# A change to a kernel

A Trainium2 kernel in Tile. Each change is traced through the code before it is run; then its result is given, and at the end why.

## The inputs

From the reference program:

~~~python
kernel_name = 'mk_xattn_ffn_d2_seqx_r8_7acc7f'
~~~

The reference program's inputs, by name, type and shape:

~~~text
x: float32 [8, 256, 128]
ctx_1024: float32 [8, 256, 128]
mask_Bx16xS2_ik1: int32 [8, 16, 256]
L0_xattn_Wq: float32 [128, 128]
L0_xattn_bq: float32 [128]
L0_xattn_Wk: float32 [128, 128]
L0_xattn_bk: float32 [128]
L0_xattn_Wv: float32 [128, 128]
L0_xattn_bv: float32 [128]
L0_ffn_W_router: float32 [128, 8]
L0_ffn_b_router: float32 [8]
L0_ffn_W1: float32 [8, 128, 512]
L0_ffn_b1: float32 [8, 512]
L0_ffn_W2: float32 [8, 512, 128]
L0_ffn_b2: float32 [8, 128]
L1_xattn_w_q: float32 [1024, 128]
L1_xattn_w_k: float32 [1024, 128]
L1_xattn_w_v: float32 [1024, 128]
L1_xattn_w_o: float32 [128, 1024]
L1_ffn_W_gate: float32 [128, 8]
L1_ffn_Wg: float32 [8, 128, 352]
L1_ffn_Wu: float32 [8, 128, 352]
L1_ffn_Wd: float32 [8, 352, 128]
~~~

## The kernel

This version passes the check below.

~~~python
import math
from contextlib import ExitStack
import concourse.bass as bass
import concourse.tile as tile
from concourse import mybir
from concourse.bass import ts
from concourse.masks import make_identity
from concourse._compat import with_exitstack
F32 = mybir.dt.float32
I32 = mybir.dt.int32
BF16 = mybir.dt.bfloat16
AF = mybir.ActivationFunctionType
ALU = mybir.AluOpType
AX = mybir.AxisListType
P = 128
B = 8
S = 256
QT = S // P
D = 128
H = 16
DK0 = 8
DK1 = 64
E = 8
FF0 = 512
FF1 = 352
G = 512
GT = G // P
NG = B * S // G
T = B * S
NT = T // P
NJ = (2 * T + E * (P - 1)) // P
ROW = D + 2
XT = T + P
NX = E * XT + E * P
NEG = -1.0e9
HUGE = 1.0e30
HH = H // 2
NS = QT * HH
LAG = 15
NC = H * DK1 // P
NU = NC // 2
NPART = 3
R_MASK = NPART * NPART * DK0
R_MAX = R_MASK + 2
R_ALL = R_MAX + NPART
VP = 32
EPS = 1e-5
CH0 = [(c * P, P) for c in range(FF0 // P)]
CH1 = [(c, min(P, FF1 - c)) for c in range(0, FF1, P)]
@with_exitstack
def kernel_body(
    ctx: ExitStack,
    tc: tile.TileContext,
    x: bass.AP,
    ctxT: bass.AP,
    hash_k: bass.AP,
    hash_q: bass.AP,
    wq0: bass.AP,
    wk0: bass.AP,
    bq0: bass.AP,
    bk0: bass.AP,
    wv0: bass.AP,
    bv0: bass.AP,
    wr0: bass.AP,
    br0: bass.AP,
    w1: bass.AP,
    b1: bass.AP,
    w2: bass.AP,
    b2: bass.AP,
    wq1: bass.AP,
    wk1: bass.AP,
    wv1: bass.AP,
    wo1: bass.AP,
    wr1: bass.AP,
    wg: bass.AP,
    wu: bass.AP,
    wd: bass.AP,
    out: bass.AP,
):
    nc = tc.nc
    cst = ctx.enter_context(tc.tile_pool(name="cst", bufs=1))
    kv = ctx.enter_context(tc.tile_pool(name="kv", bufs=2))
    wk = ctx.enter_context(tc.tile_pool(name="wk", bufs=2))
    sm = ctx.enter_context(tc.tile_pool(name="sm", bufs=2))
    dp = ctx.enter_context(tc.tile_pool(name="dp", bufs=3, space=bass.MemoryType.DRAM))
    dr = ctx.enter_context(tc.tile_pool(name="dr", bufs=1, space=bass.MemoryType.DRAM))
    ps = ctx.enter_context(tc.tile_pool(name="ps", bufs=2, space=bass.MemoryType.PSUM))
    ET = mybir.EngineType
    ctx.enter_context(tc.manual_schedule(engines={ET.PE, ET.Activation, ET.DVE, ET.SP}))
    def bank(tag, name, dt=F32):
        return ps.tile([P, 512 * 4 // mybir.dt.size(dt)], dt, tag=tag, name=name, bufs=1 if tag in ("pv", "y") else 2)
    writes = {}
    def after(dma, key):
        for w in writes.get(key, ()):
            tc.add_manual_dep(
                dma.ins, w.ins.name,
                mybir.DependencyInfo(mybir.DependencyClass.Sync, mybir.DependencyReason.DATA),
                reason="rows by index",
            )
        return dma
    def free(key, dma):
        tc.declare_no_dep(dma.ins, group=key, reason="disjoint rows")
        tc.add_to_no_dep_group(key, dma.ins)
        writes.setdefault(key, []).append(dma)
    side = []
    def tick():
        for g in list(side):
            if next(g, side) is side:
                side.remove(g)
    def drain():
        while side:
            tick()
    def load(shape, src, name, dt=F32, pool=cst, tag=None, bufs=None, eng=nc.sync):
        t = pool.tile(shape, dt, tag=tag or name, name=name, bufs=bufs)
        eng.dma_start(out=t, in_=src)
        return t
    xb = [cst.tile([P, QT, D], F32, tag=f"x{b}", name=f"x{b}") for b in range(B)]
    xt = [xb[i // QT][:, i % QT, :] for i in range(NT)]
    ct = [cst.tile([P, S], F32, tag=f"c{b}", name=f"c{b}") for b in range(B)]
    def load_x(b):
        nc.sync.dma_start(out=xb[b], in_=x[ts(b, S), :].rearrange("(t p) d -> p t d", p=P))
    def load_c(b):
        nc.sync.dma_start(out=ct[b], in_=ctxT[:, ts(b, S)])
    brow = wk.tile([1, 2, D], F32, tag="xnT4", name="brow", bufs=1)
    with nc.allow_non_contiguous_dma(reason="two rows of biases, once"):
        for i, src in enumerate((bq0, bk0)):
            nc.scalar.dma_start(
                out=brow[:, i, :].rearrange("o (d g j) -> o d g j", d=DK0, g=4),
                in_=src.rearrange("(o j z) g -> o z g j", o=1, z=32)[:, :DK0],
            )
    load_x(0)
    wq0_pad = load([P, 4, P], wq0, "wq0p", pool=wk, tag="g2", bufs=5)
    load_c(0)
    wk0_pad = load([P, 4, P], wk0, "wk0p", pool=wk, tag="g2", bufs=5)
    mask_sb = load([P, S], hash_k.rearrange("b (h s) -> (b h) s", s=S), "mask", dt=I32, pool=wk, tag="ns", bufs=4)
    load_x(1)
    load_c(1)
    wv0_sb = load([P, D], wv0, "wv0")
    bv0_sb = load([P, D], bv0.to_broadcast([P, D]), "bv0")
    load_x(2)
    load_c(2)
    wr0_sb = cst.tile([P, E], F32, tag="wr0", name="wr0")
    br0_sb = cst.tile([P, E], F32, tag="br0", name="br0")
    b2_sb = cst.tile([E, D], F32, tag="b2", name="b2")
    wr1_sb = cst.tile([P, E], F32, tag="wr1", name="wr1")
    w2_sb = cst.tile([P, E, len(CH0), D], F32, tag="w2", name="w2")
    wq1_sb = cst.tile([P, H * DK1], F32, tag="wq1", name="wq1")
    wk1_sb = cst.tile([P, H * DK1], F32, tag="wk1", name="wk1")
    wv1_sb = cst.tile([P, H * DK1], F32, tag="wv1", name="wv1")
    wo1_sb = cst.tile([P, NC, D], F32, tag="wo1", name="wo1")
    wa0 = dr.tile([E, D, FF0 + len(CH0)], F32, tag="wa0", name="wa0")
    wa1 = dr.tile([E, D, 2 * FF1], F32, tag="wa1", name="wa1")
    def put(out, in_):
        return lambda: nc.sync.dma_start(out=out, in_=in_)
    w1s = [put(wa0[e, :, :FF0], w1[e]) for e in range(E)]
    w2s = [put(w2_sb[:, e], w2[e].rearrange("(c p) d -> p c d", p=P)) for e in range(E)]
    w1s += [
        put(t[:, ts(c, 512)], src[:, ts(c, 512)])
        for c in range(2) for t, src in ((wk1_sb, wk1), (wv1_sb, wv1), (wq1_sb, wq1))
    ]
    w1s.append(put(wo1_sb, wo1.rearrange("(c p) d -> p c d", p=P)))
    later = [put(wr0_sb, wr0), put(br0_sb, br0.to_broadcast([P, E])), put(b2_sb, b2), put(wr1_sb, wr1)]
    for b in range(3, B):
        later += [lambda b=b: load_x(b), lambda b=b: load_c(b)] + w1s[:3] + w2s[:1]
        del w1s[:3], w2s[:1]
    later += w2s + w1s
    def load_packed():
        for e in range(E):
            for i, src in enumerate((wg, wu)):
                nc.sync.dma_start(out=wa1[e, :, i * FF1 : (i + 1) * FF1], in_=src[e])
                yield
    def load_later():
        for f in later:
            f()
            yield
            yield
        with nc.allow_non_contiguous_dma(reason="rows of four biases, once"):
            nc.sync.dma_start(out=wa0[:, :, FF0:], in_=b1.rearrange("p (e c) -> e p c", e=E))
        yield
        b2q = cst.tile([E, NPART, D], BF16, tag="b2q", name="b2q")
        b2r = wk.tile([E, D], F32, tag="xT", name="b2r", bufs=3)
        nc.vector.tensor_copy(b2q[:, 0, :], b2_sb)
        nc.vector.tensor_tensor(b2r, b2_sb, b2q[:, 0, :], ALU.subtract)
        nc.vector.tensor_copy(b2q[:, 1, :], b2r)
        nc.vector.tensor_tensor(b2q[:, 2, :], b2r, b2q[:, 1, :], ALU.subtract)
        yield
        for i in range(NPART):
            nc.sync.dma_start(out=b2p[i : i + 1, :], in_=b2q[:, i, :])
        for i in range(2):
            yield
            t = wk.tile([P, E, ROW], I32, tag="rows", name=f"blank{i}")
            nc.gpsimd.memset(t, 0)
            nc.gpsimd.iota(t[:, :, D : D + 1], pattern=[[P, E]], base=2 * T + i * E * P, channel_multiplier=1)
            yield
            yield
            for to in ((xs[0][E * XT :, :], xs[1][E * XT :, :]), (blank,))[i]:
                nc.sync.dma_start(out=to.rearrange("(k p) w -> p k w", p=P), in_=t.bitcast(F32))
    ident = cst.tile([P, P], F32, tag="ident", name="ident")
    make_identity(nc, ident)
    one = cst.tile([1, 1], F32, tag="one", name="one")
    nc.gpsimd.memset(one, 1.0)
    mhalf = cst.tile([P, GT], F32, tag="mhalf", name="mhalf")
    nc.gpsimd.memset(mhalf, -0.5)
    minus1 = cst.tile([P, GT], F32, tag="minus1", name="minus1")
    nc.gpsimd.memset(minus1, -1.0)
    ident_b = cst.tile([P, P], BF16, tag="identb", name="identb")
    nc.vector.tensor_copy(ident_b, ident)
    wq0_sb = cst.tile([P, D], F32, tag="wq0", name="wq0")
    wk0_sb = cst.tile([P, D], F32, tag="wk0", name="wk0")
    b2p = cst.tile([NPART, E * D], BF16, tag="b2p", name="b2p")
    xs = [dr.tile([NX, ROW], F32, tag=f"xs{l}", name=f"xs{l}") for l in range(2)]
    ys = [dr.tile([2 * T + 2 * E * P, D], F32, tag=f"ys{l}", name=f"ys{l}") for l in range(2)]
    blank = dr.tile([E * P, ROW], F32, tag="blank", name="blank")
    q9s, k9s, v0s = [], [], []
    for i in range(3):
        q9s.append(kv.tile([P, H, S], BF16, tag="q9", name=f"q9_{i}", bufs=3))
        k9s.append(kv.tile([P, H, S], BF16, tag="k9", name=f"k9_{i}", bufs=3))
    for i in range(4):
        v0s.append(kv.tile([P, QT, H, VP], F32, tag="v1", name=f"v0_{i}", bufs=4))
    ones = cst.tile([P, P], BF16, tag="ones", name="ones")
    upper = cst.tile([P, P], BF16, tag="upper", name="upper")
    dest = cst.tile([P, NT, 2], I32, tag="dest", name="dest")
    tile_no = cst.tile([P, 1], F32, tag="tno", name="tno")
    full = cst.tile([P, E, NT], F32, tag="full", name="full")
    upto = cst.tile([P, E, E], F32, tag="upto", name="upto")
    tri = cst.tile([P, S], F32, tag="tri", name="tri")
    rev = cst.tile([P, GT, E], F32, tag="rev", name="rev")
    taken = [cst.tile([P, NT + 1, E], F32, tag=f"tk{l}", name=f"tk{l}") for l in range(2)]
    minus = cst.tile([H, S], BF16, tag="minus", name="minus")
    nc.gpsimd.memset(minus, -1.0)
    def for_maxima(i):
        for r in range(R_MAX, R_ALL):
            nc.sync.dma_start(out=k9s[i][r : r + 1, :, :], in_=minus)
    def buffers(i):
        nc.gpsimd.memset(v0s[i], 0.0)
        nc.gpsimd.memset(v0s[i][:, :, :, DK0 : DK0 + 1], 1.0)
    def constants():
        nc.gpsimd.memset(v0s[3], 0.0)
        nc.gpsimd.memset(v0s[3][:, :, :, DK0 : DK0 + 1], 1.0)
        nc.gpsimd.memset(ones, 1.0)
        nc.gpsimd.affine_select(
            out=upper, in_=ones, pattern=[[1, P]], compare_op=ALU.is_gt, fill=0.0,
            base=0, channel_multiplier=-1,
        )
        nc.gpsimd.iota(dest, pattern=[[2 * P, NT], [P, 2]], base=0, channel_multiplier=1)
        nc.gpsimd.iota(tile_no, pattern=[[0, 1]], base=0, channel_multiplier=1, allow_small_or_imprecise_dtypes=True)
        nc.gpsimd.iota(
            full, pattern=[[XT, E], [P, NT]], base=0, channel_multiplier=0, allow_small_or_imprecise_dtypes=True
        )
        yield
        nc.gpsimd.memset(upto, 1.0)
        nc.gpsimd.affine_select(
            out=upto, in_=upto, pattern=[[1, E], [-1, E]], compare_op=ALU.is_ge, fill=0.0,
            base=0, channel_multiplier=0,
        )
        nc.gpsimd.memset(tri, 0.0)
        nc.gpsimd.affine_select(
            out=tri[:, P:], in_=tri[:, P:], pattern=[[-1, P]], compare_op=ALU.is_ge,
            fill=-HUGE, base=0, channel_multiplier=1,
        )
        for e in range(E):
            nc.gpsimd.memset(rev[:, :, e : e + 1], float(E - e))
        for l in range(2):
            nc.gpsimd.tensor_copy(taken[l][:, 0, :], full[:, :, 0])
        yield
    def norm_T(tiles, name, rows=None):
        n = len(tiles)
        mv = sm.tile([P, GT, 2], F32, tag="mv", name=f"mv{name}", bufs=3)
        for i, t in enumerate(tiles):
            st = sm.tile([P, 6], F32, tag="bn", name=f"st{name}_{i}", bufs=3)
            nc.vector.bn_stats(out=st, in_=t)
            nc.vector.bn_aggr(out=mv[:, i, :], in_=st)
            if i == 1 and n > 2:
                yield
        ve = sm.tile([P, GT], F32, tag="ve", name=f"ve{name}", bufs=3)
        nc.vector.tensor_scalar(ve[:, :n], mv[:, :n, 1], EPS, None, ALU.add)
        rs = sm.tile([P, GT], F32, tag="rs", name=f"rs{name}", bufs=3)
        nc.gpsimd.tensor_tensor(rs[:, :n], ve[:, :n], mhalf[:, :n], ALU.pow)
        yield
        yield
        xns = []
        for i, t in enumerate(tiles):
            if rows is None:
                xn = sm.tile([P, D], F32, tag="xn", name=f"xn{name}_{i}", bufs=4)
                to = xn
            else:
                xn = rows[:, i, 0, :D]
                to, t = rows[:, i, :, :D], t.unsqueeze(1).to_broadcast([P, 2, D])
            nc.vector.tensor_scalar(to, t, mv[:, i, 0:1], rs[:, i : i + 1], ALU.subtract, ALU.mult)
            xns.append(xn)
            if i == 1 and n > 2:
                yield
        yield
        pt = bank("pt", f"np{name}")
        for i, xn in enumerate(xns):
            nc.tensor.transpose(pt[:, ts(i, P)], xn, ident)
        xnT = wk.tile([P, n * P], F32, tag=f"xnT{n}", name=f"xnT{name}", bufs=2 if n == QT else 1)
        nc.scalar.copy(xnT, pt[:, : n * P])
        yield
        return xnT
    c0 = [{} for _ in range(B)]
    def prep0(b):
        q9, k9, v = q9s[b % 3], k9s[b % 3], v0s[b % 4]
        xnT = yield from norm_T(xt[b * QT : (b + 1) * QT], f"a{b}")
        pq = bank("pt", f"pq0_{b}")
        nc.tensor.matmul(pq[:, :S], lhsT=wq0_sb, rhs=xnT, start=True, stop=True)
        nc.tensor.matmul(pq[:, S:], lhsT=wk0_sb, rhs=ct[b], start=True, stop=True)
        f = wk.tile([P, 2, S], F32, tag="g2", name=f"qk{b}", bufs=5)
        nc.scalar.activation(f[:, 0, :], pq[:, :S], AF.Identity, bias=bqk[:, 0:1], scale=1.0 / math.sqrt(DK0))
        nc.scalar.activation(f[:, 1, :], pq[:, S:], AF.Identity, bias=bqk[:, 1:2])
        yield
        part = wk.tile([P, NPART, 2, S], BF16, tag="pT", name=f"part{b}")
        rest = wk.tile([P, 2, S], F32, tag="g2", name=f"rest{b}", bufs=5)
        eng = nc.vector if b < 2 else nc.gpsimd
        eng.tensor_copy(part[:, 0], f)
        eng.tensor_tensor(rest, f, part[:, 0], ALU.subtract)
        eng.tensor_copy(part[:, 1], rest)
        eng.tensor_tensor(part[:, 2], rest, part[:, 1], ALU.subtract)
        yield
        pv = bank("pt", f"pvp0_{b}")
        for t in range(QT):
            nc.tensor.matmul(pv[:, ts(t, D)], lhsT=ct[b][:, ts(t, P)], rhs=wv0_sb, start=True, stop=True)
        nc.vector.tensor_tensor(
            v[:, :, :, :DK0],
            pv[:, : QT * D].rearrange("p (t h d) -> p t h d", t=QT, d=DK0),
            bv0_sb.rearrange("p (h d) -> p h d", d=DK0).unsqueeze(1).to_broadcast([P, QT, H, DK0]),
            ALU.add,
        )
        yield
        for _ in range(6 if b >= 2 else 0):
            yield
        for t, k in ((q9, 0), (k9, 2)):
            for i in range(2):
                nc.sync.dma_start(
                    out=t[R_MASK + i : R_MASK + i + 1, :, :], in_=mrow[b * H : (b + 1) * H, k + i, :]
                )
            yield
        rows = dp.tile([2, R_MASK, H, S], BF16, tag="rows", name=f"rows{b}")
        for n, by in ((0, "(i j d) h s -> j (d h) i s"), (1, "(i j d) h s -> i (d h) j s")):
            to = rows[n].rearrange(by, i=NPART, j=NPART)
            eng = nc.scalar if b == 0 and n == 1 else nc.sync
            for i in range(NPART):
                eng.dma_start(out=to[i], in_=part[:, :, n, :])
                if b > 1 and i:
                    yield
        nc.sync.dma_start(out=q9[:R_MASK, :, :], in_=rows[0])
        nc.sync.dma_start(out=k9[:R_MASK, :, :], in_=rows[1])
        yield
    def scores(b, i):
        if i == 0:
            c0[b]["mx"] = sm.tile([P, QT, H], F32, tag="mx", name=f"mx{b}", bufs=3)
        u, qt = divmod(i, QT)
        sc = bank("sc", f"sc{b}_{i}").rearrange("p (h s) -> p h s", s=S)
        for k in range(2):
            h = 2 * u + k
            nc.tensor.matmul(
                sc[:, k, :], lhsT=q9s[b % 3][:R_MAX, h, ts(qt, P)], rhs=k9s[b % 3][:R_MAX, h, :],
                start=True, stop=True,
            )
        nc.vector.tensor_reduce(c0[b]["mx"][:, qt, 2 * u : 2 * u + 2], sc, AX.X, ALU.max)
    def maxima(b, hf):
        mx = c0[b]["mx"][:, :, ts(hf, HH)]
        m3 = sm.tile([P, QT, NPART, HH], BF16, tag="m3", name=f"m3_{b}_{hf}")
        rest = sm.tile([P, QT, HH], F32, tag="mrest", name=f"mrest{b}_{hf}")
        nc.vector.tensor_copy(m3[:, :, 0, :], mx)
        nc.vector.tensor_tensor(rest, mx, m3[:, :, 0, :], ALU.subtract)
        nc.vector.tensor_copy(m3[:, :, 1, :], rest)
        nc.vector.tensor_tensor(m3[:, :, 2, :], rest, m3[:, :, 1, :], ALU.subtract)
        yield
        pm = bank("pt", f"pm{b}_{hf}", BF16)
        for qt in range(QT):
            nc.tensor.transpose(
                pm[: NPART * HH, ts(qt, P)], m3[:, qt].rearrange("p r h -> p (r h)"), ident_b
            )
        mT = sm.tile([NPART * HH, S], BF16, tag="mT", name=f"mT{b}_{hf}")
        nc.scalar.copy(mT, pm[: NPART * HH, :S])
        yield
        for r in range(NPART):
            nc.sync.dma_start(
                out=q9s[b % 3][R_MAX + r : R_MAX + r + 1, ts(hf, HH), :], in_=mT[ts(r, HH), :]
            )
        yield
    def probs(b, h):
        st = bank("st", f"st{b}_{h}")
        for t in range(QT):
            nc.tensor.matmul(
                st[:, ts(t, S)], lhsT=k9s[b % 3][:R_ALL, h, ts(t, P)], rhs=q9s[b % 3][:R_ALL, h, :],
                start=True, stop=True,
            )
        if h % 4 == 0:
            c0[b][h // 4] = wk.tile([P, 4, QT, S], F32, tag="pr", name=f"pT0_{b}_{h}", bufs=3)
        pT = c0[b][h // 4][:, h % 4]
        nc.scalar.activation(pT.rearrange("p t s -> p (t s)"), st, AF.Exp)
    def values0(b, g):
        if g % 2 == 0:
            c0[b]["o"] = bank(("pv", "y")[g // 2], f"o0_{b}_{g}").rearrange("p (g s) -> p g s", s=S)
        for t in range(QT):
            for j in range(4):
                h = 4 * g + j
                nc.tensor.matmul(
                    c0[b]["o"][32 * j : 32 * j + VP, g % 2, :], lhsT=v0s[b % 4][:, t, h, :],
                    rhs=c0[b][g][:, j, t, :], start=(t == 0), stop=(t == QT - 1),
                )
    def finish0(b, hf):
        o = c0[b]["o"].rearrange("p g s -> p (g s)")
        oT = wk.tile([P, 2, S], F32, tag="g2", name=f"oT0_{b}_{hf}", bufs=5)
        nc.scalar.copy(oT.rearrange("p g s -> p (g s)"), o)
        yield
        pt = bank("pt", f"po0_{b}_{hf}")
        for t in range(QT):
            for i in range(2):
                nc.tensor.transpose(pt[:, ts(2 * t + i, P)], oT[:, i, ts(t, P)], ident)
        o = pt.rearrange("p (a z) -> p a z", z=VP)
        rd = sm.tile([P, H], F32, tag="rd", name=f"rd{b}_{hf}")
        nc.vector.reciprocal(rd, o[:, :, DK0])
        on = sm.tile([P, H, DK0], F32, tag="on", name=f"on{b}_{hf}")
        nc.vector.tensor_tensor(on, o[:, :, :DK0], rd.unsqueeze(2).to_broadcast([P, H, DK0]), ALU.mult)
        yield
        w = HH * DK0
        xi = xb[b][:, :, ts(hf, w)]
        nc.vector.tensor_tensor(xi, xi, on.rearrange("p (t h) d -> p t (h d)", t=QT), ALU.add)
    def route(l, t0, GT, eng=nc.vector):
        name = f"{l}_{t0}"
        wr, br = ((wr0_sb, br0_sb), (wr1_sb, None))[l]
        tiles = slice(t0, t0 + GT)
        rows = wk.tile([P, G // P, 2, ROW], F32, tag="rows", name=f"rows{name}")[:, :GT]
        nc.gpsimd.tensor_copy(rows[:, :, :, D].bitcast(I32), dest[:, tiles, :])
        xnT = yield from norm_T(xt[tiles], f"r{name}", rows)
        pl = bank("pt", f"pl{name}")
        for i in range(GT):
            nc.tensor.matmul(pl[:, ts(i, E)], lhsT=xnT[:, ts(i, P)], rhs=wr, start=True, stop=True)
        def s8(tag):
            return sm.tile([P, GT, E], F32, tag=tag + str(GT), name=f"{tag}{name}", bufs=1)
        def s1(tag):
            return sm.tile([P, GT], F32, tag=tag + str(GT), name=f"{tag}{name}", bufs=1)
        def over(t):
            return t.unsqueeze(2).to_broadcast([P, GT, E])
        lg = s8("lg")
        logits = pl[:, : GT * E].rearrange("p (t e) -> p t e", e=E)
        if br is None:
            nc.vector.tensor_copy(lg, logits)
        else:
            nc.vector.tensor_tensor(lg, logits, br.unsqueeze(1).to_broadcast([P, GT, E]), ALU.add)
        oh = sm.tile([P, 2, GT, E], F32, tag=f"oh{GT}", name=f"oh{name}", bufs=1)
        def first_max(src, k):
            m, cand, c = s1(f"m{k}"), s8(f"ca{k}"), s1(f"c{k}")
            nc.vector.tensor_reduce(m, src, AX.X, ALU.max)
            nc.vector.tensor_tensor(cand, src, over(m), ALU.is_equal)
            nc.vector.tensor_tensor(cand, cand, rev[:, :GT], ALU.mult)
            nc.vector.tensor_reduce(c, cand, AX.X, ALU.max)
            nc.vector.tensor_tensor(oh[:, k], rev[:, :GT], over(c), ALU.is_equal)
            return m
        m1 = first_max(lg, 0)
        yield
        rest = s8("rest")
        nc.vector.scalar_tensor_tensor(rest, oh[:, 0], -HUGE, lg, ALU.mult, ALU.add)
        m2 = first_max(rest, 1)
        both = sm.tile([P, GT, E], BF16, tag=f"both{GT}", name=f"both{name}")
        eng.tensor_tensor(both, oh[:, 0], oh[:, 1], ALU.add)
        d, ex = s1("d"), s1("ex")
        eng.tensor_tensor(d, m2, m1, ALU.subtract)
        nc.scalar.activation(ex, d, AF.Exp)
        yield
        pr = bank("pt", f"pr{name}")[:, : 2 * GT * E].rearrange("p (a t e) -> p a t e", a=2, e=E)
        for a, m in enumerate((upper, ones)):
            nc.tensor.matmul(
                pr[:, a].rearrange("p t e -> p (t e)"), lhsT=m, rhs=both.rearrange("p t e -> p (t e)"),
                start=True, stop=True,
            )
        if eng is nc.gpsimd:
            seen = sm.tile([P, 2, GT, E], F32, tag=f"seen{GT}", name=f"seen{name}", bufs=1)
            nc.scalar.copy(seen, pr)
            pr = seen
        for i in range(GT):
            k = t0 + i
            eng.tensor_tensor(taken[l][:, k + 1, :], taken[l][:, k, :], pr[:, 1, i, :], ALU.add)
        rank = s8("rank")
        eng.tensor_tensor(rank, pr[:, 0], taken[l][:, tiles, :], ALU.add)
        slot = sm.tile([P, 2, GT, E], F32, tag=f"slot{GT}", name=f"slot{name}", bufs=1)
        eng.tensor_tensor(slot, oh, rank.unsqueeze(1).to_broadcast([P, 2, GT, E]), ALU.mult)
        at = sm.tile([P, 2, GT], F32, tag=f"at{GT}", name=f"at{name}", bufs=1)
        if eng is nc.vector:
            eng.tensor_reduce(at, slot, AX.X, ALU.add)
        else:
            for n in (4, 2, 1):
                to = at.unsqueeze(3) if n == 1 else slot[:, :, :, :n]
                eng.tensor_tensor(to, slot[:, :, :, :n], slot[:, :, :, n : 2 * n], ALU.add)
        ati = sm.tile([P, 2, GT], I32, tag=f"ati{GT}", name=f"ati{name}", bufs=2)
        eng.tensor_copy(ati, at)
        eng.tensor_scalar(d, ex, 1.0, None, ALU.add)
        if eng is nc.vector:
            eng.reciprocal(rows[:, :, 0, D + 1], d)
        else:
            eng.tensor_tensor(rows[:, :, 0, D + 1], d, minus1[:, :GT], ALU.pow)
        eng.tensor_tensor(rows[:, :, 1, D + 1], ex, rows[:, :, 0, D + 1], ALU.mult)
        for i in range(GT):
            for k in range(2):
                to = bass.IndirectOffsetOnAxis(ap=ati[:, k, i : i + 1], axis=0)
                free(
                    f"xs{l}",
                    nc.gpsimd.indirect_dma_start(
                        out=xs[l][:, :], out_offset=to, in_=rows[:, i, k, :], in_offset=None
                    ),
                )
    def table(l):
        n = taken[l][:, NT, :]
        last = sm.tile([P, E], I32, tag="last", name=f"last{l}")
        nc.vector.tensor_copy(last, n)
        has = sm.tile([P, E, NT], F32, tag="has", name=f"has{l}", bufs=1)
        nc.vector.tensor_tensor(has, n.unsqueeze(2).to_broadcast([P, E, NT]), full, ALU.is_gt)
        nt = sm.tile([P, E], F32, tag="nt", name=f"nt{l}")
        nc.vector.tensor_reduce(nt, has, AX.X, ALU.add)
        cum = sm.tile([P, E, E], F32, tag="cum", name=f"cum{l}", bufs=1)
        nc.vector.tensor_tensor(cum, nt.unsqueeze(1).to_broadcast([P, E, E]), upto, ALU.mult)
        end = sm.tile([P, E], F32, tag="end", name=f"end{l}")
        nc.vector.tensor_reduce(end, cum, AX.X, ALU.add)
        past = sm.tile([P, 2, E], F32, tag="past", name=f"past{l}")
        nc.vector.tensor_scalar(past[:, 0, :], end, tile_no, None, ALU.is_le)
        nc.vector.tensor_tensor(past[:, 1, :], past[:, 0, :], nt, ALU.mult)
        ek = sm.tile([P, 2], F32, tag="ek", name=f"ek{l}")
        nc.vector.tensor_reduce(ek, past, AX.X, ALU.add)
        k = sm.tile([P, 2], F32, tag="k", name=f"k{l}")
        nc.vector.tensor_scalar(k[:, 0:1], ek[:, 1:2], tile_no, -float(P), ALU.subtract, ALU.mult)
        tab = sm.tile([P, 2], I32, tag="tab", name=f"tab{l}")
        nc.vector.scalar_tensor_tensor(tab[:, 1:2], ek[:, 0:1], float(XT), k[:, 0:1], ALU.mult, ALU.add)
        nc.vector.tensor_scalar(tab[:, 0:1], ek[:, 0:1], float(E - 1), None, ALU.min)
        for i in range(E):
            eng = (nc.sync, nc.scalar)[i % 2]
            row = eng.value_load(last[0:1, i : i + 1], min_val=0, max_val=NX - P)
            free(f"xs{l}", eng.dma_start(out=xs[l][bass.ds(row, P), :], in_=blank[ts(i, P), :]))
        return tab
    def experts(l, tab):
        ch = (CH0, CH1)[l]
        w2nd = second[l].rearrange("p e c d -> p (e c d)")
        regs, tiles = {}, {}
        def look_up(j):
            def get(i, eng, hi):
                return nc.values_load(
                    tab[j : j + 1, i : i + 1], engines=(eng,), min_val=0, max_val=hi,
                    skip_runtime_bounds_check_because="table() keeps it in range for any counts",
                )
            e, row, pe = get(0, ET.SP, E - 1), get(1, ET.SP, NX - P), get(0, ET.PE, E - 1)
            regs[j] = (e, row, pe)
        def fetch(j):
            e, row, _ = regs[j]
            xj = wk.tile([P, ROW], F32, tag="xj", name=f"xj{l}_{j}", bufs=10)
            after(nc.sync.dma_start(out=xj, in_=xs[l][bass.ds(row, P), :]), f"xs{l}")
            src = (wa0, wa1)[l]
            if j % 2 == 0:
                tiles["w"] = wk.tile([P, 2, 2 * FF1], F32, tag="pr", name=f"wj{l}_{j}", bufs=3)
            wj = tiles["w"][:, j % 2, : src.shape[2]]
            nc.sync.dma_start(out=wj, in_=src[bass.ds(e, 1), :, :].rearrange("o p w -> p (o w)"))
            tiles[j] = {"x": xj, "w": wj}
        def flip(j):
            pt = bank("pt", f"px{l}_{j}")[:, :P]
            nc.tensor.transpose(pt, tiles[j]["x"][:, :D], ident)
            xT = wk.tile([P, P], F32, tag="xT", name=f"xT{l}_{j}", bufs=3)
            (nc.vector.tensor_copy if l == 0 else nc.scalar.copy)(xT, pt)
            tiles[j]["xT"] = xT
        def hidden(j):
            xT, wj = tiles[j]["xT"], tiles[j]["w"]
            if l == 0:
                hs, phs = [], []
                for z in range(2):
                    hs.append(wk.tile([P, 2, P], F32, tag="g2", name=f"h{l}_{j}_{z}", bufs=5))
                    phs.append(bank(("sc", "st")[z], f"ph{l}_{j}_{z}"))
                    for i in range(2):
                        o = (2 * z + i) * P
                        nc.tensor.matmul(phs[z][:, ts(i, P)], lhsT=wj[:, o : o + P], rhs=xT, start=True, stop=True)
                for i in range(2):
                    bias = [wj[:, FF0 + c : FF0 + c + 1] for c in (i, 2 + i)]
                    nc.scalar.activation(hs[0][:, i, :], phs[0][:, ts(i, P)], AF.Relu, bias=bias[0])
                    nc.vector.tensor_scalar(hs[1][:, i, :], phs[1][:, ts(i, P)], bias[1], 0.0, ALU.add, ALU.max)
                tiles[j]["h"] = [hs[c // 2][:, c % 2, :] for c in range(len(ch))]
                return
            h = wk.tile([P, len(ch), P], F32, tag="g2", name=f"h{l}_{j}", bufs=5)
            ph = bank("sc", f"ph{l}_{j}")
            for c, (o, n) in enumerate(ch):
                nc.tensor.matmul(ph[:n, ts(c, P)], lhsT=wj[:, o : o + n], rhs=xT, start=True, stop=True)
            pu = bank("st", f"pu{l}_{j}")
            for c, (o, n) in enumerate(ch):
                nc.tensor.matmul(pu[:n, ts(c, P)], lhsT=wj[:, FF1 + o : FF1 + o + n], rhs=xT, start=True, stop=True)
            k, n = len(ch) - 1, ch[-1][1]
            s = wk.tile([P, len(ch), P], F32, tag="ns", name=f"s{l}_{j}", bufs=4)
            for part, cols in ((slice(0, P), slice(0, k)), (slice(0, n), slice(k, k + 1))):
                a = slice(cols.start * P, cols.stop * P)
                nc.scalar.activation(s[part, cols, :].rearrange("p c s -> p (c s)"), ph[part, a], AF.Silu)
                nc.vector.tensor_tensor(
                    h[part, cols, :].rearrange("p c s -> p (c s)"),
                    s[part, cols, :].rearrange("p c s -> p (c s)"), pu[part, a], ALU.mult,
                )
            tiles[j]["h"] = [h[:, c, :] for c in range(len(ch))]
        def result(j):
            t = tiles.pop(j)
            e = regs.pop(j)[2]
            y = bank(("y", "pv")[j % 2], f"y{l}_{j}")[:, :D]
            if l == 0:
                nc.tensor.matmul(y, lhsT=ones[:NPART, :], rhs=b2p[:, bass.ds(e * D, D)], start=True, stop=False)
            for c, (o, n) in enumerate(ch):
                nc.tensor.matmul(
                    y, lhsT=t["h"][c][:n, :], rhs=w2nd[:n, bass.ds(e * (len(ch) * D) + c * D, D)],
                    start=(l == 1 and c == 0), stop=(c == len(ch) - 1),
                )
            yj = wk.tile([P, D], F32, tag="yj", name=f"yj{l}_{j}", bufs=3)
            nc.vector.tensor_scalar(yj, y, t["x"][:, D + 1 : D + 2], None, ALU.mult)
            to = bass.IndirectOffsetOnAxis(ap=t["x"][:, D : D + 1].bitcast(I32), axis=0)
            free(f"ys{l}", nc.gpsimd.indirect_dma_start(out=ys[l][:, :], out_offset=to, in_=yj, in_offset=None))
        ahead = 4
        for j in range(ahead):
            look_up(j)
        for j in range(ahead):
            fetch(j)
        flip(0)
        for j in range(NJ + 1):
            if j + ahead < NJ:
                look_up(j + ahead)
            if j < NJ:
                hidden(j)
            if j + 1 < NJ:
                flip(j + 1)
            if j >= 1:
                result(j - 1)
            if j + ahead < NJ:
                fetch(j + ahead)
            tick()
    def combine(l, b):
        tag, bufs = ("pr", 3) if l == 1 or b < 2 else ("xnT4", 1)
        y = wk.tile([P, QT, 2, D], F32, tag=tag, name=f"yy{l}_{b}", bufs=bufs)
        src = ys[l][ts(b, 2 * S), :].rearrange("(a p) d -> p a d", p=P)
        after(nc.sync.dma_start(out=y.rearrange("p t k d -> p (t k) d"), in_=src), f"ys{l}")
        yield
        eng = nc.gpsimd if l == 1 and b % 3 == 2 else nc.vector
        eng.tensor_tensor(y[:, :, 0, :], y[:, :, 0, :], y[:, :, 1, :], ALU.add)
        eng.tensor_tensor(xb[b], xb[b], y[:, :, 0, :], ALU.add)
        if l == 1:
            nc.sync.dma_start(out=out[ts(b, S), :].rearrange("(t p) d -> p t d", p=P), in_=xb[b])
    c1 = [{} for _ in range(B)]
    def project(b, w, which):
        c = c1[b]
        pb = bank("pt", f"p{which}1_{b}_{w}")
        if which == "v":
            hf, t = divmod(w, 2)
            if t == 0:
                c["v", hf] = kv.tile([P, QT, 512], F32, tag="v1", name=f"v1_{b}_{hf}", bufs=4)
            nc.tensor.matmul(pb, lhsT=ct[b][:, ts(t, P)], rhs=wv1_sb[:, ts(hf, 512)], start=True, stop=True)
            nc.vector.tensor_copy(c["v", hf][:, t, :], pb)
            return
        if w == 0:
            c[which] = kv.tile([P, NC, S], F32, tag=which + "9", name=f"{which}1_{b}", bufs=3)
        for i in range(2):
            wt, src = (wk1_sb, ct[b]) if which == "k" else (wq1_sb, c["xnT"])
            nc.tensor.matmul(pb[:, ts(i, S)], lhsT=wt[:, ts(2 * w + i, P)], rhs=src, start=True, stop=True)
        to = c[which][:, 2 * w : 2 * w + 2, :].rearrange("p c s -> p (c s)")
        if which == "k":
            nc.vector.tensor_copy(to, pb)
        else:
            nc.scalar.activation(to, pb, AF.Copy, scale=1.0 / math.sqrt(DK1))
    def enter1(b):
        yield from combine(0, b)
        c1[b]["xnT"] = yield from norm_T(xt[b * QT : (b + 1) * QT], f"b{b}")
    def keys_values(b):
        for w in range(NU):
            project(b, w, "k")
            yield
            project(b, w, "v")
            yield
    units = [{} for _ in range(B * NU)]
    def scores1(k):
        b, w = divmod(k, NU)
        u = units[k]
        u["s"] = {}
        for a in range(2):
            c = 2 * w + a
            for r in range(2):
                u["s"][a, r] = bank(("sc", "st")[a], f"s1_{k}_{a}_{r}")
            for qt, n in ((1, S), (0, P)):
                for r in range(2):
                    rows = slice(DK1 * r, DK1 * (r + 1))
                    nc.tensor.matmul(
                        u["s"][a, r][:, (1 - qt) * S : (1 - qt) * S + n],
                        lhsT=c1[b]["q"][rows, c, ts(qt, P)], rhs=c1[b]["k"][rows, c, :n],
                        start=True, stop=True,
                    )
        u["sum"] = sm.tile([P, 8], F32, tag="sum", name=f"sum{k}", bufs=4)
        u["p"] = wk.tile([P, 4, S + P], F32, tag="pr", name=f"p1_{k}", bufs=3)
    def least(k, i):
        u = units[k]
        s = u["s"][divmod(i, 2)]
        ns = wk.tile([P, S + P], F32, tag="ns", name=f"ns{k}_{i}", bufs=4)
        nm = sm.tile([P, 2], F32, tag="nm", name=f"nm{k}_{i}", bufs=4)
        for a, (o, n) in enumerate(((0, S), (S, P))):
            nc.vector.tensor_tensor_reduce(
                out=ns[:, o : o + n], in0=s[:, o : o + n], in1=tri[:, S - n :], scale=-1.0, scalar=3.0e38,
                op0=ALU.add, op1=ALU.min, accum_out=nm[:, a : a + 1],
            )
        u["n", i] = (ns, nm)
    def exps(k, i):
        u = units[k]
        ns, nm = u.pop(("n", i))
        p = u["p"][:, i, :]
        for a, (o, n) in enumerate(((0, S), (S, P))):
            nc.scalar.activation(
                p[:, o : o + n], ns[:, o : o + n], AF.Exp, bias=nm[:, a : a + 1], scale=-1.0,
                accum_out=u["sum"][:, 2 * i + a : 2 * i + a + 1],
            )
    def normalise(k):
        u = units[k]
        rd = sm.tile([P, 8], F32, tag="rd1", name=f"rd1_{k}", bufs=2)
        nc.vector.reciprocal(rd, u["sum"])
        rd = rd.rearrange("p (i a) -> p i a", a=2)
        for a, (o, n) in enumerate(((0, S), (S, P))):
            p = u["p"][:, :, o : o + n]
            nc.gpsimd.tensor_tensor(p, p, rd[:, :, a : a + 1].to_broadcast([P, 4, n]), ALU.mult)
    def flip1(k, z):
        u = units[k]
        if z == 0:
            u["pT"] = wk.tile([P, 12, P], F32, tag="pT", name=f"pT1_{k}", bufs=2)
        pt = bank("pt", f"pt1_{k}_{z}")
        for n in range(4):
            i, m = divmod(4 * z + n, 3)
            nc.tensor.transpose(pt[:, ts(n, P)], u["p"][:, i, (S, 0, P)[m] :][:, :P], ident)
        to = u["pT"][:, 4 * z : 4 * z + 4, :].rearrange("p a q -> p (a q)")
        (nc.vector.tensor_copy if z == 1 else nc.scalar.copy)(to, pt)
    def values1(k):
        b, w = divmod(k, NU)
        u = units[k]
        o = bank("pv", f"o1_{k}").rearrange("p (a s) -> p a s", s=S)
        v = c1[b]["v", w // 2]
        for a in range(2):
            for t in range(QT):
                for r in range(2):
                    i = 2 * a + r
                    cols = ts(4 * (w % 2) + i, DK1)
                    pT = u["pT"][:, 3 * i + 2 * t : 3 * i + 2 + t, :].rearrange("p a q -> p (a q)")
                    nc.tensor.matmul(
                        o[DK1 * r : DK1 * (r + 1), a, t * P :], lhsT=v[:, t, cols], rhs=pT,
                        start=(t == 0), stop=True, skip_group_check=True,
                    )
        oT = wk.tile([P, 2, S], F32, tag="g2", name=f"oT1_{k}", bufs=5)
        nc.vector.tensor_copy(oT.rearrange("p a s -> p (a s)"), o.rearrange("p a s -> p (a s)"))
        c1[b].setdefault("oT", []).append(oT)
    def output(b, qt):
        y = bank("y", f"y1_{b}_{qt}")[:, :D]
        for c in range(NC):
            nc.tensor.matmul(
                y, lhsT=c1[b]["oT"][c // 2][:, c % 2, ts(qt, P)], rhs=wo1_sb[:, c, :],
                start=(c == 0), stop=(c == NC - 1),
            )
        xi = xt[b * QT + qt]
        nc.vector.tensor_tensor(xi, y, xi, ALU.add)
    def attention1():
        n = B * NU
        for k in range(n + 4):
            b, w = divmod(k, NU)
            here, flips = k < n, 0 <= k - 2 < n
            if here:
                scores1(k)
                if w == NU - 2 and b + 3 < B:
                    side.append(enter1(b + 3))
            if 0 <= k - 1 < n:
                normalise(k - 1)
            nxt = b + 1 < B and here
            for z in range(3):
                if flips:
                    flip1(k - 2, z)
                if here:
                    least(k, z)
                if nxt:
                    project(b + 1, w, "kvq"[z])
                if here:
                    exps(k, z)
            bo, wo = divmod(k - 6, NU)
            tick()
            if here:
                least(k, 3)
            if 0 <= bo < B and wo in (0, 1):
                output(bo, wo)
                if wo == 1 and (bo % 2 == 1 or bo == B - 2) and bo + 1 < B:
                    m = QT if bo == B - 2 else GT
                    side.append(route(1, QT * (bo + 1) - m, m))
            if flips:
                values1(k - 2)
            if here:
                exps(k, 3)
    for t, pad in ((wq0_sb, wq0_pad), (wk0_sb, wk0_pad)):
        nc.gpsimd.tensor_copy(
            t.rearrange("p (d h) -> p h d", h=H),
            pad.rearrange("p g (j z) -> p (g j) z", z=32)[:, :, :DK0],
        )
    bqk = cst.tile([P, 2], F32, tag="bqk", name="bqk")
    pb = bank("pt", "pb")
    for i in range(2):
        nc.tensor.matmul(pb[:, i : i + 1], lhsT=brow[:, i, :], rhs=one, start=True, stop=True)
    nc.vector.tensor_scalar(bqk[:, 0:1], pb[:, 0:1], 1.0 / math.sqrt(DK0), None, ALU.mult)
    nc.vector.tensor_copy(bqk[:, 1:2], pb[:, 1:2])
    mrow = wk.tile([P, 4, S], BF16, tag="ns", name="mrow", bufs=4)
    first = prep0(0)
    next(first)
    next(first)
    next(first)
    nc.vector.tensor_scalar(mrow[:, 0, :], mask_sb, NEG, None, ALU.mult)
    nc.vector.tensor_scalar(mrow[:, 1, :], mask_sb, -NEG, NEG, ALU.mult, ALU.add)
    nc.vector.tensor_scalar(mrow[:, 2, :], mask_sb, -1.0, 1.0, ALU.mult, ALU.add)
    nc.vector.tensor_copy(mrow[:, 3, :], mask_sb)
    side.append(first)
    tick()
    tick()
    for i in range(3):
        buffers(i)
    tick()
    side.append(prep0(1))
    drain()
    for i in range(3):
        for_maxima(i)
    side += [constants(), load_later()]
    for n in range(NS * B + LAG + 24):
        b, i = divmod(n, NS)
        if n < NS * B:
            scores(b, i)
        if 0 <= n - LAG < H * B:
            probs(*divmod(n - LAG, H))
        g, r = divmod(n - LAG - 5, 4)
        if r == 0 and 0 <= g < 4 * B:
            values0(*divmod(g, 4))
            if g % 2:
                side.append(finish0(g // 4, g % 4 // 2))
        if i in (HH, 0) and HH <= n <= NS * B:
            side.append(maxima((n - 1) // NS, 1 if i == 0 else 0))
        if i == 2 and b + 2 < B:
            side.append(prep0(b + 2))
        if i == 6 and b in (3, 5, 7):
            side.append(route(0, 2 * (b - 3), GT, nc.gpsimd))
        if n == NS * B + 6:
            side.append(route(0, NT - 2 * QT, QT))
        if n == NS * B + 8:
            side.append(keys_values(0))
        tick()
    second = {0: w2_sb}
    side.append(route(0, NT - QT, QT))
    drain()
    experts(0, table(0))
    second[1] = cst.tile([P, E, len(CH1), D], F32, tag="w2", name="wd")
    side += [enter1(0), enter1(1)]
    drain()
    for w in range(NU):
        project(0, w, "q")
    side.append(enter1(2))
    tick()
    tick()
    side.append(load_packed())
    for c, (o, m) in enumerate(CH1):
        nc.sync.dma_start(out=second[1][:m, :, c, :], in_=wd[:, o : o + m, :].rearrange("e p d -> p e d"))
    attention1()
    side.append(route(1, NT - QT, QT))
    drain()
    experts(1, table(1))
    for b in range(B):
        side.append(combine(1, b))
    drain()
def _layout(inputs):
    import numpy as np
    a = {k: np.asarray(v) for k, v in inputs.items()}
    def heads0(w):
        t = np.zeros((D, 4, 4, 32), w.dtype)
        t[..., :DK0] = w.T.reshape(D, 4, 4, DK0)
        return t.reshape(D, 4, P)
    def bias0(v):
        t = np.zeros((4, 32, 4), v.dtype)
        t[:, :DK0, :] = v.reshape(4, 4, DK0).transpose(1, 2, 0)
        return t.reshape(P, 4)
    mask = a["mask_Bx16xS2_ik1"]
    laid = {
        "x": a["x"].reshape(B * S, D),
        "ctxT": a["ctx_1024"].reshape(B * S, D).T,
        "hash_k": mask.reshape(B, H * S),
        "hash_q": mask.reshape(B, H, QT, P).transpose(3, 0, 2, 1).reshape(P, B * QT * H),
        "wq0": heads0(a["L0_xattn_Wq"]),
        "wk0": heads0(a["L0_xattn_Wk"]),
        "bq0": bias0(a["L0_xattn_bq"]),
        "bk0": bias0(a["L0_xattn_bk"]),
        "wv0": a["L0_xattn_Wv"].T,
        "bv0": a["L0_xattn_bv"].reshape(1, D),
        "wr0": a["L0_ffn_W_router"],
        "br0": a["L0_ffn_b_router"].reshape(1, E),
        "w1": a["L0_ffn_W1"],
        "b1": a["L0_ffn_b1"].reshape(E, FF0 // P, P).transpose(2, 0, 1).reshape(P, -1),
        "w2": a["L0_ffn_W2"],
        "b2": a["L0_ffn_b2"],
        "wq1": a["L1_xattn_w_q"].T,
        "wk1": a["L1_xattn_w_k"].T,
        "wv1": a["L1_xattn_w_v"].T,
        "wo1": a["L1_xattn_w_o"].T,
        "wr1": a["L1_ffn_W_gate"],
        "wg": a["L1_ffn_Wg"],
        "wu": a["L1_ffn_Wu"],
        "wd": a["L1_ffn_Wd"],
    }
    return {k: np.ascontiguousarray(v) for k, v in laid.items()}
def kernel(**inputs):
    import concourse.bacc as _bacc
    from concourse.bass_utils import run_bass_kernel_spmd as _run
    nc = _bacc.Bacc("TRN2", target_bir_lowering=False, num_devices=1)
    arrays, args = {}, []
    for name, v in _layout(inputs).items():
        arrays[f"in_{name}"] = v
        args.append(nc.dram_tensor(f"in_{name}", v.shape, mybir.dt.from_np(v.dtype), kind="ExternalInput").ap())
    args.append(nc.dram_tensor("out_0", (B * S, D), F32, kind="ExternalOutput").ap())
    with tile.TileContext(nc) as tc:
        kernel_body(tc, *args)
    r = _run(nc, [arrays], core_ids=[0])
    return r.results[0]["out_0"].reshape(B, S, D)
~~~

## The check

Each version is built for the chip and then run in the instruction-level simulator with its race detector on. The run must end, and the outputs must be finite and agree with the reference within bounds. A version can fail by a data race, a semaphore race, a deadlock, NaN or inf, wrong values, a read of memory that it has not written, or a refusal by the build. The simulator fills memory that was never written with NaN and refuses most reads of bytes that still belong to an earlier tile. Tile gives a tile its slot at its first write; tiles of one tag take their slots in the order in which the code first writes them, while other ready work may be reordered; a deadlock over slots is found when the kernel is built.

## Change 1, to the kernel above

~~~diff
--- before.py
+++ after.py
@@ -87,7 +87,11 @@
     ps = ctx.enter_context(tc.tile_pool(name="ps", bufs=2, space=bass.MemoryType.PSUM))
     ET = mybir.EngineType
     ctx.enter_context(tc.manual_schedule(engines={ET.PE, ET.Activation, ET.DVE, ET.SP}))
+    third = ["pt", "pt", "y"]
     def bank(tag, name, dt=F32):
+        if tag == "any":
+            third.append(third.pop(0))
+            tag = third[-1]
         return ps.tile([P, 512 * 4 // mybir.dt.size(dt)], dt, tag=tag, name=name, bufs=1 if tag in ("pv", "y") else 2)
     writes = {}
     def after(dma, key):
@@ -107,6 +111,15 @@
         for g in list(side):
             if next(g, side) is side:
                 side.remove(g)
+    turn = []
+    def one_by_one(g):
+        def run():
+            while turn:
+                yield from turn[0]
+                turn.pop(0)
+        turn.append(g)
+        if len(turn) == 1:
+            side.append(run())
     def drain():
         while side:
             tick()
@@ -207,7 +220,8 @@
     nc.vector.tensor_copy(ident_b, ident)
     wq0_sb = cst.tile([P, D], F32, tag="wq0", name="wq0")
     wk0_sb = cst.tile([P, D], F32, tag="wk0", name="wk0")
-    b2p = cst.tile([NPART, E * D], BF16, tag="b2p", name="b2p")
+    b2p = cst.tile([P, E * D], BF16, tag="b2p", name="b2p")
+    nc.gpsimd.memset(b2p, 0.0)
     xs = [dr.tile([NX, ROW], F32, tag=f"xs{l}", name=f"xs{l}") for l in range(2)]
     ys = [dr.tile([2 * T + 2 * E * P, D], F32, tag=f"ys{l}", name=f"ys{l}") for l in range(2)]
     blank = dr.tile([E * P, ROW], F32, tag="blank", name="blank")
@@ -232,8 +246,10 @@
         for r in range(R_MAX, R_ALL):
             nc.sync.dma_start(out=k9s[i][r : r + 1, :, :], in_=minus)
     def buffers(i):
-        nc.gpsimd.memset(v0s[i], 0.0)
-        nc.gpsimd.memset(v0s[i][:, :, :, DK0 : DK0 + 1], 1.0)
+        nc.vector.memset(v0s[i], 0.0)
+        nc.vector.memset(v0s[i][:, :, :, DK0 : DK0 + 1], 1.0)
+    for i in range(3):
+        buffers(i)
     def constants():
         nc.gpsimd.memset(v0s[3], 0.0)
         nc.gpsimd.memset(v0s[3][:, :, :, DK0 : DK0 + 1], 1.0)
@@ -335,12 +351,21 @@
                     out=t[R_MASK + i : R_MASK + i + 1, :, :], in_=mrow[b * H : (b + 1) * H, k + i, :]
                 )
             yield
+        if b == 0:
+            queues = [nc.sync, nc.scalar, nc.sync, nc.scalar, nc.gpsimd]
+            for i in range(NPART):
+                for j in range(NPART):
+                    r = (i * NPART + j) * DK0
+                    for n, t in ((0, q9), (1, k9)):
+                        queues.append(queues.pop(0))
+                        queues[-1].dma_start(out=t[r : r + DK0, :, :], in_=part[:, (i, j)[n], n, :])
+            yield
+            return
         rows = dp.tile([2, R_MASK, H, S], BF16, tag="rows", name=f"rows{b}")
         for n, by in ((0, "(i j d) h s -> j (d h) i s"), (1, "(i j d) h s -> i (d h) j s")):
             to = rows[n].rearrange(by, i=NPART, j=NPART)
-            eng = nc.scalar if b == 0 and n == 1 else nc.sync
             for i in range(NPART):
-                eng.dma_start(out=to[i], in_=part[:, :, n, :])
+                nc.sync.dma_start(out=to[i], in_=part[:, :, n, :])
                 if b > 1 and i:
                     yield
         nc.sync.dma_start(out=q9[:R_MASK, :, :], in_=rows[0])
@@ -456,9 +481,9 @@
         nc.vector.scalar_tensor_tensor(rest, oh[:, 0], -HUGE, lg, ALU.mult, ALU.add)
         m2 = first_max(rest, 1)
         both = sm.tile([P, GT, E], BF16, tag=f"both{GT}", name=f"both{name}")
-        eng.tensor_tensor(both, oh[:, 0], oh[:, 1], ALU.add)
+        nc.vector.tensor_tensor(both, oh[:, 0], oh[:, 1], ALU.add)
         d, ex = s1("d"), s1("ex")
-        eng.tensor_tensor(d, m2, m1, ALU.subtract)
+        nc.vector.tensor_tensor(d, m2, m1, ALU.subtract)
         nc.scalar.activation(ex, d, AF.Exp)
         yield
         pr = bank("pt", f"pr{name}")[:, : 2 * GT * E].rearrange("p (a t e) -> p a t e", a=2, e=E)
@@ -495,6 +520,8 @@
         eng.tensor_tensor(rows[:, :, 1, D + 1], ex, rows[:, :, 0, D + 1], ALU.mult)
         for i in range(GT):
             for k in range(2):
+                if eng is nc.gpsimd:
+                    yield
                 to = bass.IndirectOffsetOnAxis(ap=ati[:, k, i : i + 1], axis=0)
                 free(
                     f"xs{l}",
@@ -595,7 +622,7 @@
             e = regs.pop(j)[2]
             y = bank(("y", "pv")[j % 2], f"y{l}_{j}")[:, :D]
             if l == 0:
-                nc.tensor.matmul(y, lhsT=ones[:NPART, :], rhs=b2p[:, bass.ds(e * D, D)], start=True, stop=False)
+                nc.tensor.matmul(y, lhsT=ones, rhs=b2p[:, bass.ds(e * D, D)], start=True, stop=False)
             for c, (o, n) in enumerate(ch):
                 nc.tensor.matmul(
                     y, lhsT=t["h"][c][:n, :], rhs=w2nd[:n, bass.ds(e * (len(ch) * D) + c * D, D)],
@@ -637,7 +664,7 @@
     c1 = [{} for _ in range(B)]
     def project(b, w, which):
         c = c1[b]
-        pb = bank("pt", f"p{which}1_{b}_{w}")
+        pb = bank("any" if b else "pt", f"p{which}1_{b}_{w}")
         if which == "v":
             hf, t = divmod(w, 2)
             if t == 0:
@@ -710,12 +737,13 @@
         rd = rd.rearrange("p (i a) -> p i a", a=2)
         for a, (o, n) in enumerate(((0, S), (S, P))):
             p = u["p"][:, :, o : o + n]
-            nc.gpsimd.tensor_tensor(p, p, rd[:, :, a : a + 1].to_broadcast([P, 4, n]), ALU.mult)
+            eng = nc.vector if k == B * NU - 1 and a == 1 else nc.gpsimd
+            eng.tensor_tensor(p, p, rd[:, :, a : a + 1].to_broadcast([P, 4, n]), ALU.mult)
     def flip1(k, z):
         u = units[k]
         if z == 0:
             u["pT"] = wk.tile([P, 12, P], F32, tag="pT", name=f"pT1_{k}", bufs=2)
-        pt = bank("pt", f"pt1_{k}_{z}")
+        pt = bank("any", f"pt1_{k}_{z}")
         for n in range(4):
             i, m = divmod(4 * z + n, 3)
             nc.tensor.transpose(pt[:, ts(n, P)], u["p"][:, i, (S, 0, P)[m] :][:, :P], ident)
@@ -740,7 +768,7 @@
         nc.vector.tensor_copy(oT.rearrange("p a s -> p (a s)"), o.rearrange("p a s -> p (a s)"))
         c1[b].setdefault("oT", []).append(oT)
     def output(b, qt):
-        y = bank("y", f"y1_{b}_{qt}")[:, :D]
+        y = bank("pv", f"y1_{b}_{qt}")[:, :D]
         for c in range(NC):
             nc.tensor.matmul(
                 y, lhsT=c1[b]["oT"][c // 2][:, c % 2, ts(qt, P)], rhs=wo1_sb[:, c, :],
@@ -755,10 +783,15 @@
             here, flips = k < n, 0 <= k - 2 < n
             if here:
                 scores1(k)
-                if w == NU - 2 and b + 3 < B:
-                    side.append(enter1(b + 3))
+                if w == 0 and 1 <= b and b + 2 < B:
+                    side.append(enter1(b + 2))
             if 0 <= k - 1 < n:
                 normalise(k - 1)
+            bo, wo = divmod(k - 6, NU)
+            if 0 <= bo < B and wo in (0, 1):
+                output(bo, wo)
+                if wo == 1 and bo + 1 < B:
+                    one_by_one(route(1, QT * bo, QT))
             nxt = b + 1 < B and here
             for z in range(3):
                 if flips:
@@ -769,19 +802,14 @@
                     project(b + 1, w, "kvq"[z])
                 if here:
                     exps(k, z)
-            bo, wo = divmod(k - 6, NU)
             tick()
             if here:
                 least(k, 3)
-            if 0 <= bo < B and wo in (0, 1):
-                output(bo, wo)
-                if wo == 1 and (bo % 2 == 1 or bo == B - 2) and bo + 1 < B:
-                    m = QT if bo == B - 2 else GT
-                    side.append(route(1, QT * (bo + 1) - m, m))
             if flips:
                 values1(k - 2)
             if here:
                 exps(k, 3)
+            tick()
     for t, pad in ((wq0_sb, wq0_pad), (wk0_sb, wk0_pad)):
         nc.gpsimd.tensor_copy(
             t.rearrange("p (d h) -> p h d", h=H),
@@ -805,8 +833,6 @@
     side.append(first)
     tick()
     tick()
-    for i in range(3):
-        buffers(i)
     tick()
     side.append(prep0(1))
     drain()
@@ -829,14 +855,14 @@
         if i == 2 and b + 2 < B:
             side.append(prep0(b + 2))
         if i == 6 and b in (3, 5, 7):
-            side.append(route(0, 2 * (b - 3), GT, nc.gpsimd))
+            one_by_one(route(0, 2 * (b - 3), GT, nc.gpsimd))
         if n == NS * B + 6:
-            side.append(route(0, NT - 2 * QT, QT))
+            one_by_one(route(0, NT - 2 * QT, QT))
         if n == NS * B + 8:
             side.append(keys_values(0))
         tick()
     second = {0: w2_sb}
-    side.append(route(0, NT - QT, QT))
+    one_by_one(route(0, NT - QT, QT))
     drain()
     experts(0, table(0))
     second[1] = cst.tile([P, E, len(CH1), D], F32, tag="w2", name="wd")
@@ -851,7 +877,7 @@
     for c, (o, m) in enumerate(CH1):
         nc.sync.dma_start(out=second[1][:m, :, c, :], in_=wd[:, o : o + m, :].rearrange("e p d -> p e d"))
     attention1()
-    side.append(route(1, NT - QT, QT))
+    one_by_one(route(1, NT - QT, QT))
     drain()
     experts(1, table(1))
     for b in range(B):
~~~

### Trace

**Step 1. Hunks in order.**
- `bank` gains "any", rotating pt, pt, y.
- `one_by_one` chains generators through `turn`.
- `b2p` becomes [P, 1024] with a zero memset.
- `buffers` moves to DVE and to the top.
- `prep0(0)` writes q9/k9 with 18 direct DMAs on sync, scalar and gpsimd.
- `route`: `both` and `d` move to DVE, with yields between the gpsimd scatters.
- `result`: lhsT is all of `ones`.
- `project` (b≥1) and `flip1` use "any"; `output` uses pv.
- The last unit's second normalise runs on DVE.
- `attention1`: enter1(b+2) at w==0, output moved earlier, routes always two tiles, two ticks per k.
- The old `buffers` call is removed; layer 0 and final routes use `one_by_one`.

**Step 2. Bias matmul.** K is now 128. Does every partition of `b2p` hold data? `nc.gpsimd.memset(b2p, 0.0)` fills 128 rows; the load_later DMAs then overwrite rows 0..2, an overlap Tile tracks. `ones` is [128,128] bf16 from `constants()`. The sum is three parts plus 125 zeros. Bytes per partition stay 2048, and the value is unchanged.

**Step 3. buffers.** `v0s` exists before the call, and fp32 memset on DVE into SBUF is legal. v0_0..2 still get their slots before v0_3. prep0's write of `v[:, :, :, :DK0]` comes later on DVE, and columns 8 (1.0) and 9..31 (0) stay intact. The old call sat after the second tick, before that same write, so nothing depended on its place.

**Step 4. prep0(0).** The old path gave q9 row (i,j,d) part i and k9 row (i,j,d) part j. The new one uses `part[:, (i, j)[n], n, :]` with r = (3i+j)*8: n=0 takes i, n=1 takes j. First trip i=j=0 gives rows 0..7; middle i=1,j=1 gives 32..39; last gives 64..71. All 72 rows are covered, and 72, 73 come from mrow.

Is the shape legal? Destination [8,16,256], source [128,256], 32768 elements each. Source partition d*16+h maps in flat order to partition d, head h, matching the `(d h)` order. Dim 0 is the partition on both sides and later dims stay within a row, so the DMA page's warning about a later dim stepping partitions does not apply. The dtype is bf16 on both sides, so no cast. Unequal ranks already occur with `minus` [16,256] into [1,16,256], but there the extra dim is 1. The builder's shape check is not printed, so some doubt stays. Completion across three queues is unordered; scores depends on every DMA through Tile's semaphores, and destinations are disjoint.

**Step 5. one_by_one.** Can a generator be lost? `run` pops after each finish and exits in the same `next` when `turn` is empty, so len==1 after an append exactly means no live runner. It is never called inside a tick. Layer 0 routes start at n=54, 86, 118. A gpsimd route takes about 17 ticks, so the third ends near n=134, when route(0,12,2) is queued. Batch 6 is finished by n≈131 and batch 7 by ≈147, before its route. The `taken` chain runs 0,4,8,12,14 in order.

**Step 6. route engines.** DVE writes `d` (bufs=1), ACT reads it, gpsimd overwrites it, and the next route's DVE write waits for gpsimd. All edges point backwards in code order. `rows` (2 slots) now lives up to 8 ticks longer; blank0 and blank1 arrive about n=80, between routes ending near 71 and starting at 86. No cycle forms.

**Step 7. PSUM.** Banks are sc 2, st 2, pt 2, pv 1, y 1 = 8. Could "any" hit y while it is held? In layer 0, `c0["o"]` holds y across iterations, but keys_values(0) uses b=0, so "pt". In attention1, y is used only by flip1 and project, each evacuated in the same call. pv is used by values1 and output, both evacuated in the same call. output's start flag clears pv's bits only after values1's groups are complete. The single bank serialises but each wait is on an earlier instruction.

**Step 8. enter1 timing.** NU=4. xnT is written in the fifth segment. enter1(2) has two ticks before the loop, then k=0 gives two, and k=1 middle writes it; project(2,0,"q") needs it at k=4. enter1(3) is added at k=4, written at k=6 middle, needed at k=8. The last, enter1(7), is added at k=20, written k=22, needed k=24. Batches 0..7 are all covered.

**Step 9. xnT2 slots, the main suspicion.** Layer 1 routes of two tiles now share tag xnT2 (bufs=2) with the long-lived `c1[b]["xnT"]`. Run by hand: xnT(2) lives k=1..7, xnT(3) k=6..11. route(1,0,2) is added at k=7, with two segments at k=7, the third at k=8 middle, and its xnT write at k=8 end; xnT(2) was last read at k=7. Its own last read is `pl` at k=9 middle. xnT(4) is written at k=10 middle, while xnT(3) is still needed through k=11. One slot is free: the route's. Strict rotation would demand xnT(3)'s slot and deadlock PE against ACT. Slots come from a pool of free ones, however, so the released slot serves. Next trip: route added k=11, write k=12 end, read k=13 middle, xnT(5) at k=14 middle, same pattern. Last: xnT(7) at k=22 with the route of k=19 released at k=21. No third live tile ever appears.

**Step 10. Other attention tags.** xnT4 (bufs=1) now serves only the `yy0` tiles here, each released by its add before the next DMA. `mv`, `rs` have 3 slots for at most two users. `output(b,0)` at k=4b+6 needs oT of unit 4b+3, written by values1 at k=4b+5. g2 has five slots: oT of unit 5 comes at k=7 after output(0,1) has released four. The final output is at k=35, inside range(36).

**Step 11. Routes in layer 1.** bo=0..6 give t0=0..12, then NT-QT=14: all 16 tiles once. Each is queued after `output(bo,1)`, and DVE order plus Tile's edges put the sum before bn_stats. At two ticks per k a route's seven segments finish before the next arrives four k later.

**Step 12. Last normalise.** At k=32, DVE multiplies columns 256..383 of four rows after the reciprocal, while gpsimd takes 0..255. They are disjoint, all eight sums were written at k=31, and flip1(31) at k=33 waits on both. The same-engine read of `rd` is synchronised by Tile.

**Step 13. Weighing.** No certain fault emerges. The riskiest new access is the xnT2 sharing, closed by the route's `pl` matmul releasing its slot at k=9 before xnT(4) at k=10, given a free pool. Next is the [128,256] to [8,16,256] DMA, whose element order is right but whose acceptance rests on an unprinted check. The forecast is a pass, with a slot deadlock or build refusal as the remaining risks.

Verdict before the run: it passes the check (chance of passing: 82 in 100).

### Result

The version passed the check. It also gave the right result on a Trainium2 chip.

## Why change 1 passed

A near version deadlocked:

~~~text
DeadlockException: Deadlock detected!
Tile rows1_4_6253 (needed by I-6254, InstTensorCopy from kernel.py::452) is waiting for a slot of tag 'rows' of pool 'wk' (bufs=2); all of that tag's slots are held by rows1_0_5336, rows1_2_5795.
Tile yy0_6_6145 (needed by I-6146, InstDMACopy from kernel.py::657) is waiting for a slot of tag 'xnT4' of pool 'wk' (bufs=1); all of that tag's slots are held by yy0_5_5687.
Tile xnTr1_0_5467 (needed by I-5468, InstTensorCopy from kernel.py::314) is waiting for a slot of tag 'xnT2' of pool 'wk' (bufs=2); all of that tag's slots are held by xnTb3_5043, xnTb4_5443.
[cut]
~~~

From that version to this one:

~~~diff
--- before.py
+++ after.py
@@ -784,6 +784,6 @@
             if here:
                 scores1(k)
-                if w == NU - 2 and b + 3 < B:
-                    side.append(enter1(b + 3))
+                if w == 0 and 1 <= b and b + 2 < B:
+                    side.append(enter1(b + 2))
             if 0 <= k - 1 < n:
                 normalise(k - 1)
~~~

The easiest place to break is tag `xnT2` (two slots), shared by the long-lived `c1[b]["xnT"]` and, in layer 1, by the two-tile `route`. The line that keeps it right is `if w == 0 and 1 <= b and b + 2 < B:`.

With it, `enter1(3)` starts at k=4 and writes its xnT at the middle tick of k=6. `project(3, w, "q")` reads it at k=8 to 11. The first route is queued at k=7, writes at the end of k=8 and is last read by `pl` in the middle of k=9. xnT of batch 4 comes in the middle of k=10, so at most two tiles are live.

The near version starts at `w == NU - 2` with `b + 3`. Batch 3 is then written at k=4 and batch 4 at k=8 middle. At k=8 end both slots are full: batch 3 is still read through k=11, and batch 4 through k=15. The message names this: `xnTr1_0_5467` waits while `xnTb3_5043` and `xnTb4_5443` hold the slots. The reads that would free batch 3 stand later in code order than the blocked copy. The waits on `rows` and `xnT4` likely follow from it.

The deciding rule comes from the message: a tile waits while all of its tag's slots are held. The version also ran correctly on the chip.

The trace in hindsight. Step 9 decided it: it found the `xnT2` sharing and traced k=6 to k=10, the same tag that the near version's message names.



Step 9 rested on a guess that slots come from a free pool; the pass fits it. Step 4 left open the shape check of the [128,256] to [8,16,256] DMA; the build accepted it, and the check and the chip run gave right values. Step 10's `xnT4` and step 6's `rows` accounts hold for this version.

To carry over. When a short-lived tile joins a tag whose other tiles live across many iterations, write down the first write and last read of every tile of that tag, tick by tick, and count those live at each first write against `bufs`, above all where a prefetch start decides how long one is held.
